# A change to a kernel

A Trainium2 kernel in raw Bass. Each change is traced through the code before it is run; then its result is given, and at the end why.

## The inputs

From the reference program:

~~~python
kernel_name = 'mk_flamingo_gated_d4_seqx_r8_9e8736'
~~~

The reference program's inputs, by name, type and shape:

~~~text
x: float32 [16, 64, 128]
ctx_1024: float32 [16, 64, 128]
itok_BxS_8_8191: int32 [16, 64]
itok_BxS2_1_8191: int32 [16, 64]
mask_BxSxS2_if1: int32 [16, 64, 64]
mask_BxS2_bk0: bool [16, 64]
g_xattn: float32 [4]
g_ffn: float32 [4]
L0_xattn_W: float32 [128, 256]
L0_xattn_b: float32 [128]
L0_ffn_Wq: float32 [128, 256]
L0_ffn_bq: float32 [256]
L0_ffn_bn_gamma: float32 [32]
L0_ffn_bn_beta: float32 [32]
L0_ffn_sub_key0: float32 [32, 16]
L0_ffn_sub_key1: float32 [32, 16]
L0_ffn_expert_down: float32 [128, 128]
L0_ffn_expert_up: float32 [128, 128]
L1_xattn_W_q: float32 [128, 128]
L1_xattn_W_k: float32 [128, 128]
L1_xattn_W_v: float32 [128, 128]
L1_xattn_W_o: float32 [128, 128]
L1_ffn_rW1: float32 [64, 128]
L1_ffn_rb1: float32 [64]
L1_ffn_ln_g: float32 [64]
L1_ffn_ln_b: float32 [64]
L1_ffn_rW2: float32 [8, 64]
L1_ffn_rb2: float32 [8]
L1_ffn_qW: float32 [8, 128, 128]
L1_ffn_qb: float32 [8, 128]
L1_ffn_kW: float32 [8, 128, 128]
L1_ffn_kb: float32 [8, 128]
L1_ffn_vW: float32 [8, 128, 128]
L1_ffn_vb: float32 [8, 128]
L1_ffn_oW: float32 [8, 128, 128]
L1_ffn_ob: float32 [8, 128]
L2_xattn_Wq: float32 [128, 128]
L2_xattn_Wk: float32 [128, 128]
L2_xattn_Wv: float32 [128, 128]
L2_xattn_Wo: float32 [128, 128]
L2_ffn_gate_w: float32 [16, 128]
L2_ffn_w1: float32 [16, 64, 128]
L2_ffn_w3: float32 [16, 64, 128]
L2_ffn_w2: float32 [16, 128, 64]
L2_ffn_sw1: float32 [64, 128]
L2_ffn_sw3: float32 [64, 128]
L2_ffn_sw2: float32 [128, 64]
L3_xattn_ln_x_g: float32 [128]
L3_xattn_ln_x_b: float32 [128]
L3_xattn_ln_l_g: float32 [128]
L3_xattn_ln_l_b: float32 [128]
L3_xattn_q_gamma: float32 [64]
L3_xattn_k_gamma: float32 [64]
L3_xattn_W_q: float32 [128, 128]
L3_xattn_W_kv: float32 [128, 256]
L3_xattn_W_out: float32 [128, 128]
L3_xattn_b_out: float32 [128]
L3_ffn_fast_b: float32 [16, 16]
L3_ffn_w_fc: float32 [512, 128]
L3_ffn_w_proj: float32 [128, 512]
L3_ffn_u: float32 [512, 16]
L3_ffn_v: float32 [16, 128]
L3_ffn_gate: float32 []
~~~

## The kernel

This version passes the check below. Parts that the changes do not touch are left out, as marked.

~~~python
from contextlib import ExitStack
import numpy as np
import concourse.bass as bass
from concourse import mybir
F32 = mybir.dt.float32
I32 = mybir.dt.int32
BF16 = mybir.dt.bfloat16
ACT = mybir.ActivationFunctionType
ALU = mybir.AluOpType
AX = mybir.AxisListType
P = 128
BATCH, SEQ, DIM = 16, 64, 128
TOKENS = BATCH * SEQ
TILES = TOKENS // P
HEADS, HEAD_DIM = 16, 8
HALF = 512
PK_HEADS, PK_KEYS, PK_TOP = 8, 32, 4
PK_EXPERTS = 128
PK_GROUPS = 2 * PK_HEADS
PK_FAR = PK_EXPERTS // PK_KEYS
# ... lines 21 to 26 left out
CHUNKS = HIDDEN // P
EPS = 1e-5
MASKED = -1e30
# ... lines 30 to 33 left out
POOL_HEADS = 12
# ... lines 35 to 58 left out
def build(nc, d_x, d_ctx, d_ctxt, d_pack, d_gates, d_qpos, d_kpos, d_mask, d_keep, d_out):
    ctx = ExitStack()
    with ctx:
        def sb(name, cols, dt=F32):
            return ctx.enter_context(nc.sbuf_tensor(name, [P, cols], dt))
        def sem(name):
            return ctx.enter_context(nc.semaphore(name))
        bank = [ctx.enter_context(nc.psum_tensor(f"bank{i}", [P, HALF], F32)) for i in range(8)]
        pack = sb("pack", PACK_COLS)
        def W(name, a=0, n=None, rows=P):
            at, width = OFFSET[name]
            return pack[0:rows, at + a:at + a + (width if n is None else n)]
        X = sb("X", TOKENS)
        H = sb("H", TOKENS)
        HT = sb("HT", TOKENS)
        CT = sb("ctxT", TOKENS)
        KBD = sb("KBD", RING_K * 2 * HEADS * SEQ)
        SCR = sb("scratch", 16384)
        VM = sb("VM", RING_V * 2 * PAIRS_H * V_COLS)
        QT = sb("QT", RING_Q * P)
        KT = sb("KT", RING_Q * P)
        PB = sb("probs", 2 * HEADS * SEQ)
        PTB = sb("probsT", 2 * HEADS * SEQ)
        OTB = sb("heads_outT", 2 * P)
        gates_in = sb("gates_in", 8)
        gate = sb("gate", 8)
# ... lines 85 to 90 left out
        qposf = sb("qposf", TILES)
        kpos = PB[:, 0:TILES * SEQ].bitcast(I32)
        mask = PB[:, TILES * SEQ:2 * TILES * SEQ].bitcast(I32)
        ND = QT[:, 0:TILES * SEQ]
        MADD = QT[:, TILES * SEQ:2 * TILES * SEQ]
        small = sb("small", 512)
# ... lines 97 to 101 left out
        Xt = X[:, :].rearrange("p (t d) -> p t d", t=TILES)
# ... lines 103 to 108 left out
        ident = W("ident")
# ... lines 110 to 117 left out
        gate_ready = sem("gate_ready")
# ... lines 119 to 126 left out
        class Order:
            def __init__(self, eng, own):
                self.eng, self.sem, self.n = eng, own, 0
            def mark(self, ins):
                ins.then_inc(self.sem, 1)
                self.n += 1
            def settle(self):
                self.eng.wait_ge(self.sem, self.n)
            def link(self, ins):
                self.mark(ins)
                self.settle()
# ... lines 138 to 141 left out
        def norm_vector(v, order, src, dst, n, meanwhile=None):
# ... lines 143 to 151 left out
            for j in range(2):
                v.wait_ge(std_ready, 2 * n + j + 1)
                order.link(v.reciprocal(rstd[:, 4 * j:4 * j + 4], rstd[:, 4 * j:4 * j + 4]))
                for t in range(4 * j, 4 * j + 4):
                    v.tensor_scalar(dst(t), src(t), MV[:, t, 0:1], rstd[:, t:t + 1], ALU.subtract, ALU.mult)\
# ... lines 157 to 162 left out
        def turn_tensor(pe, src, norm_n, banks=(0, 1)):
            for t in range(TILES):
                pe.wait_ge(normed, TILES * norm_n + t + 1)
                ins = pe.transpose(bank[banks[t // 4]][:, P * (t % 4):P * (t % 4) + P], src(t), ident)
                if t % 4 == 3:
                    ins.then_inc(turned, 1)
        def turn_scalar(a, n, banks=(0, 1)):
            for j in range(2):
                a.wait_ge(turned, 2 * n + j + 1)
                a.copy(HT[:, HALF * j:HALF * j + HALF], bank[banks[j]][:, :]).then_inc(ht_ready, 1)
        def x_tile(t):
            return Xt[:, t, :]
        def h_tile(t):
            return Ht[:, t, :]
        def ht(t, n=1):
            return HT[:, P * t:P * (t + n)]
        def add_to_x(v, k, half, src):
            xs = X[:, HALF * half:HALF * half + HALF]
            return v.scalar_tensor_tensor(xs, src, gate[:, k:k + 1], xs, ALU.mult, ALU.add)
        CS = small[:, 0:BATCH]
        CSB = SCR[:, 0:TOKENS]
        def l0x_vector(v, o):
            v.wait_ge(in_x, 16)
            norm_vector(v, o, x_tile, h_tile, 0, meanwhile=lambda: context_mean_vector(v, o))
            v.wait_ge(gate_ready, 1)
            for j in range(2):
                v.wait_ge(l0_out, j + 1)
                add_to_x(v, 0, j, bank[2 + j][:, :])
        def context_mean_vector(v, o):
            v.wait_ge(in_ctx, 16)
            o.link(v.tensor_reduce(CS, CT[:, :].rearrange("p (b s) -> p b s", b=BATCH), AX.X, ALU.add))
            v.tensor_scalar(CSB.rearrange("p (b s) -> p b s", b=BATCH),
                            CS[:, :, None].to_broadcast([P, BATCH, SEQ]), 1.0 / SEQ, None, ALU.mult)\
                .then_inc(ctx_mean, 1)
        def four_rows(pe, k, name, width=P, n=4):
            row = W("rows", row_at[name], width, rows=1)[:, None, :].to_broadcast([1, n, width])
# ... lines 199 to 207 left out
                pe.matmul(bank[2 + t // 4][:, P * (t % 4):P * (t % 4) + P], CSB[:, P * t:P * t + P], W("w2t"),
                          start=False, stop=False)
            for t in range(TILES):
                pe.wait_ge(ht_ready, t // 4 + 1)
                ins = pe.matmul(bank[2 + t // 4][:, P * (t % 4):P * (t % 4) + P], ht(t), W("w1t"),
                                start=False, stop=(t % 4 == 3))
                if t % 4 == 3:
                    ins.then_inc(l0_out, 1)
# ... lines 216 to 238 stand in the diff
        pk_q, pk_qa = sem("pk_q"), sem("pk_qa")
# ... lines 240 to 258 stand in the diff
        def l0f_spread_keys_vector(v, o):
            v.wait_ge(pk_keyr, 1)
            o.link(v.reciprocal(knorm, knorm))
            shape = [P, 4, 2 * PK_KEYS]
            v.tensor_tensor(keybd.rearrange("p (h k) -> p h k", h=4), W("pk_keys").rearrange("p (h k) -> p h k", h=4),
                            knorm[:, None, :].to_broadcast(shape), ALU.mult).then_inc(pk_keys, 1)
        def l0f_vector(v, o):
# ... lines 266 to 269 left out
            for a_ in range(2):
                for j in range(2):
                    v.wait_ge(pk_qa, 2 * a_ + j + 1)
                    o.mark(v.bn_stats(st[:, 2 * a_ + j, :], qa[:, a_, HALF * j:HALF * j + HALF]))
            o.settle()
            for a_ in range(2):
                o.mark(v.bn_aggr(agg[:, a_, :], st[:, 2 * a_:2 * a_ + 2, :].rearrange("p a c -> p (a c)")))
            o.settle()
            msq = pkst[:, 28:30]
            o.link(v.tensor_tensor(msq, agg[:, :, 0], agg[:, :, 0], ALU.mult))
            v.tensor_tensor(agg[:, :, 1], agg[:, :, 1], msq, ALU.add).then_inc(pk_rowstat, 1)
            v.wait_ge(pk_stat, 1)
# ... lines 282 to 285 left out
            o.link(v.tensor_tensor(qvar, stat[:, 1:2], mean2, ALU.subtract))
            v.tensor_scalar(pkst[:, 34:35], qvar, EPS, None, ALU.add).then_inc(pk_qvar, 1)
            v.wait_ge(pk_qrstd, 1)
            scale, shift = pkst[:, 36:37], pkst[:, 37:38]
            o.link(v.reciprocal(pkst[:, 35:36], pkst[:, 35:36]))
            o.link(v.tensor_tensor(scale, pkst[:, 35:36], W("pk_gamma"), ALU.mult))
            o.link(v.tensor_tensor(pkst[:, 38:39], stat[:, 0:1], scale, ALU.mult))
            o.link(v.tensor_tensor(shift, W("pk_beta"), pkst[:, 38:39], ALU.subtract))
            for a_ in range(2):
                v.tensor_scalar(qn[:, a_, :], qa[:, a_, :], scale, shift, ALU.mult, ALU.add).then_inc(pk_qn, 1)
            l0f_spread_keys_vector(v, o)
            v.wait_ge(pk_norm2, 1)
# ... lines 298 to 349 stand in the diff
            for a_ in range(2):
                for j in range(2):
# ... lines 352 to 357 stand in the diff
            for a_ in range(2):
                ins = pe.matmul(bank[2][:, 0:2], W("pk_mean"), agg[:, a_, :], start=(a_ == 0), stop=(a_ == 1))
            ins.then_inc(pk_stat, 1)
            for a_ in range(2):
                pe.wait_ge(pk_sq, a_ + 1)
            for j in range(2):
                for a_ in range(2):
                    at = 64 * j + 32 * a_
                    ins = pe.matmul(bank[3][at:at + 32, :], W("pk_group"), sq[:, a_, HALF * j:HALF * j + HALF],
                                    start=True, stop=True)
            ins.then_inc(pk_norm2, 1)
            pe.wait_ge(pk_qvar, 1)
            pe.wait_ge(pk_n2, 1)
            for c in range(4):
                ins = pe.transpose(bank[2][:, P * c:P * c + P], n2[:, P * c:P * c + P], ident)
# ... lines 373 to 403 stand in the diff
            for a_ in range(2):
                for j in range(2):
# ... lines 406 to 447 stand in the diff
        a_t, a_r = sem("a_t"), sem("a_r")
        a_norm = [sem("a_norm_pool"), sem("a_norm_vector")]
# ... lines 450 to 456 stand in the diff
            def __init__(self, first, gate_k, wq, wk, wv, wo, rope=False, biased=False, keys=None):
                self.first, self.n, self.gate_k = first, TILES, gate_k
                self.wq, self.wk, self.wv, self.wo = wq, wk, wv, wo
                self.rope, self.biased, self.keys = rope, biased, keys
        spread_keys = SCR[:, 0:8192].rearrange("p (u b h k) -> p u b h k", u=RING_K, b=2, h=HEADS)
        cross1 = Attention(0, 2, "a1_q", "a1_k", "a1_v", "a1_o", biased=True, keys=spread_keys)
        cross2 = Attention(TILES, 4, None, None, "a2_v", "a2_o", rope=True, keys=KBDu)
        bias1 = KBD[:, :].rearrange("p (t h k) -> p t h k", t=TILES, h=HEADS)
        S_BANK, PT_BANK, O_BANK, PJ_BANK, Y_BANK = (0, 1), (2, 3), 4, (5, 6), 7
        def attend_tensor(pe, A):
            for s in range(A.n + lead_out + 1):
                i = s - lead_t
                if 0 <= i < A.n:
                    g = A.first + i
                    for half in range(2):
# ... lines 472 to 474 left out
                        for j in range(4):
                            at = 1024 * (g % 2) + HALF * half + P * j
                            ins = pe.transpose(bank[PT_BANK[half]][:, P * j:P * j + P], PB[:, at:at + P], ident)
                        ins.then_inc(a_t, 1)
                i = s - lead_s
                if 0 <= i < A.n:
                    g = A.first + i
# ... lines 482 to 488 left out
                    for half in range(2):
                        if g > 0:
                            pe.wait_ge(a_sub, 2 * (g - 1) + half + 1)
                        if A.biased:
                            pe.matmul(bank[S_BANK[half]][:, :], ident,
                                      bias1[:, i, 8 * half:8 * half + 8, :].rearrange("p h k -> p (h k)"),
# ... lines 495 to 502 left out
                if 0 <= i < A.n:
                    g = A.first + i
# ... lines 505 to 509 left out
                    for b in range(2):
                        for j in (0, 2, 4, 6, 1, 3, 5, 7):
                            at = 1024 * (g % 2) + P * j + SEQ * b
                            ins = pe.matmul(bank[O_BANK][V_COLS * (j // 2):V_COLS * (j // 2 + 1), SEQ * b:SEQ * b + SEQ],
                                            VMu[:, g % RING_V, b, j, :], PTB[:, at:at + SEQ],
# ... lines 515 to 517 left out
                if i < A.n:
                    g, t = A.first + i, i
# ... lines 520 to 540 left out
        def attend_scalar(a, A):
            for s in range(A.n + lead_pv + 1):
                i = s - 1
                if 0 <= i < A.n:
# ... lines 545 to 547 left out
                    if not A.rope:
# ... lines 549 to 552 left out
                        a.mul(QT[:, q0:q0 + P], pj[:, P:2 * P], SCALE8).then_inc(a_q, 1)
# ... lines 554 to 573 left out
                if 0 <= i < A.n:
                    g = A.first + i
                    for half in range(2):
# ... lines 577 to 580 left out
                        a.copy(PTB[:, at:at + HALF], bank[PT_BANK[half]][:, :]).then_inc(a_pt[half], 1)
# ... lines 582 to 589 left out
                if 0 <= i < A.n:
                    g = A.first + i
                    for half in range(2):
                        a.wait_ge(a_sub, 2 * g + half + 1)
                        at = 1024 * (g % 2) + HALF * half
                        a.activation(PB[:, at:at + HALF], PB[:, at:at + HALF], ACT.Exp).then_inc(a_exp, 1)
        def attend_vector(v, o, A):
            for s in range(lead_s, A.n + lead_out + 2):
                i = s - lead_n
                if 0 <= i < A.n:
# ... lines 600 to 604 left out
                    for half in range(2):
                        v.wait_ge(a_exp, 2 * g + half + 1)
                        v.tensor_reduce(sums[half], probs[:, 8 * half:8 * half + 8], AX.X, ALU.add)\
                            .then_inc(a_sum, 1)
                    for half in range(2):
                        v.wait_ge(a_sum, 2 * g + half + 1)
                        if A.biased:
                            o.link(v.tensor_scalar(sums[half], sums[half], 1.0, None, ALU.add))
                        v.reciprocal(sums[half], sums[half]).then_inc(a_inv, 1)
# ... lines 614 to 616 left out
                    v.scalar_tensor_tensor(probs[:, 8:16], probs[:, 8:16], gated,
                                           sums[1][:, :, None].to_broadcast([P, 8, SEQ]), ALU.mult, ALU.mult)\
                        .then_inc(a_norm[1], 1)
                i = s - lead_out - 1
                if 0 <= i < A.n:
                    g, t = A.first + i, i
                    v.wait_ge(a_out, g + 1)
                    v.scalar_tensor_tensor(Xt[:, t, :], bank[Y_BANK][:, 0:P], gate[:, A.gate_k:A.gate_k + 1],
                                           Xt[:, t, :], ALU.mult, ALU.add).then_inc(a_x, 1)
                i = s - lead_s
                if 0 <= i < A.n:
                    g = A.first + i
# ... lines 629 to 634 left out
                    for half, (probs, scores, m) in enumerate(parts):
                        v.wait_ge(a_s, 2 * g + half + 1)
                        v.tensor_reduce(m, scores, AX.X, ALU.max).then_inc(a_max, 1)
                    if g >= 2:
                        v.wait_ge(a_t, 2 * (g - 1))
                    for half, (probs, scores, m) in enumerate(parts):
                        v.wait_ge(a_max, 2 * g + half + 1)
                        v.tensor_tensor(probs, scores, m[:, :, None].to_broadcast([P, 8, SEQ]),
                                        ALU.subtract).then_inc(a_sub, 1)
        def attend_pool(gp, A):
            for s in range(A.n + lead_n):
                i = s - 1
                if 0 <= i < A.n:
                    g = A.first + i
# ... lines 649 to 655 left out
                    shape = [P, 2, POOL_HEADS, SEQ]
                    gp.tensor_tensor(A.keys[:, g % RING_K, :, 0:POOL_HEADS, :], keys[:, :, None, :].to_broadcast(shape),
                                     W("head_rows", 0, POOL_HEADS)[:, None, :, None].to_broadcast(shape), ALU.mult)\
                        .then_inc(a_kbd[0], 1)
                i = s - lead_n
                if 0 <= i < A.n:
                    g = A.first + i
# ... lines 663 to 665 left out
                    r = rsum[:, 8 * (g % 2):8 * (g % 2) + 8]
                    gp.tensor_tensor(probs, probs, r[:, :, None].to_broadcast([P, 8, SEQ]), ALU.mult)\
                        .then_inc(a_norm[0], 1)
        def l1x_vector(v, o):
            norm_vector(v, o, x_tile, h_tile, 2)
            attend_vector(v, o, cross1)
        def l1x_pool(g):
            attend_pool(g, cross1)
# ... lines 674 to 686 stand in the diff
        def pick(v, o, logits, n, top, sub_sem, exp_sem, out, buf):
            lt, et, mt = (x.rearrange("p (t e) -> p t e", t=TILES) for x in buf[0:3])
            m8t = buf[3].rearrange("p (t e) -> p t e", t=TILES)
            o.link(v.tensor_copy(lt, logits))
            for t in range(TILES):
                o.mark(v.max(m8t[:, t, :], lt[:, t, :]))
            o.settle()
            o.mark(v.tensor_tensor(mt, lt, m8t[:, :, top - 1:top].to_broadcast([P, TILES, n]), ALU.is_ge))
            v.tensor_tensor(et, lt, m8t[:, :, 0:1].to_broadcast([P, TILES, n]), ALU.subtract).then_inc(sub_sem, 1)
            v.wait_ge(exp_sem, 1)
            o.settle()
            o.link(v.tensor_tensor(mt, mt, et, ALU.mult))
            o.link(v.tensor_reduce(rsum[:, 0:TILES], mt, AX.X, ALU.add))
            o.link(v.reciprocal(rsum[:, TILES:2 * TILES], rsum[:, 0:TILES]))
            return v.tensor_tensor(out, mt, rsum[:, TILES:2 * TILES, None].to_broadcast([P, TILES, n]), ALU.mult)
# ... lines 702 to 709 left out
        vbd = SCR[:, 0:8192].rearrange("p (r b h c) -> p r b h c", r=2, b=4, h=PAIRS_H)
        qx = SCR[:, 8192:16384].rearrange("p (r h b c) -> p r h b c", r=2, h=PAIRS_H, b=4)
        pick_t = PB[:, :].rearrange("p (s t) -> p s t", s=2)
        ohx = PTB[:, :].rearrange("p (s t c) -> p s t c", s=2, t=TILES)
        pair_p = (KT[:, 0:HALF], KT[:, HALF:2 * HALF], P2[:, :])
        pair_pt = (PTB[:, 0:HALF], PTB[:, HALF:2 * HALF])
        pair_o = (PTB[:, 2 * HALF:3 * HALF], PTB[:, 3 * HALF:4 * HALF])
# ... lines 717 to 721 left out
        lt, top0, top1, first_at = small[:, 0:64], small[:, 64:72], small[:, 72:80], small[:, 80:88]
        gap, g_first, g_second = small[:, 88:96], small[:, 96:104], small[:, 104:112]
        eq, pri = small[:, 128:192], small[:, 192:256]
        oh = (small[:, 256:320], small[:, 320:384])
        go = (small[:, 384:448], small[:, 448:512])
        pair_w = (small[:, 0:64], small[:, 64:128])
# ... lines 728 to 731 left out
        QUARTER_PIECES = 2 * PAIRS_H + 4
# ... lines 733 to 736 left out
        def pieces_of(u, part):
            first = QUARTER_PIECES * (u // 8 + 1)
            if first >= len(pieces):
                return range(0)
            k = 2 * (u % 8) + part
            return range(first + QUARTER_PIECES * k // 16, first + QUARTER_PIECES * (k + 1) // 16)
# ... lines 743 to 793 left out
        def choose_vector(v, o):
# ... lines 795 to 797 left out
            for s_, top in enumerate((top0, top1)):
                o.link(v.tensor_reduce(top, by_expert(lt), AX.X, ALU.max))
                if s_ == 1:
                    v.tensor_tensor(gap, top1, top0, ALU.subtract).then_inc(r_sub, 1)
# ... lines 802 to 821 left out
            v.tensor_tensor(GATES[:, :], go[0], go[1], ALU.add).then_inc(r_gates, 1)
        def l1f_vector(v, o):
# ... lines 824 to 832 left out
            for s in range(UNITS + 4):
                u = s
                if u < UNITS:
                    m = rowmax[:, 8 * (u % 2):8 * (u % 2) + 8]
                    scores = bank[u % 2][:, :].rearrange("p (h k) -> p h k", h=8)
# ... lines 838 to 846 left out
                if s >= 7 and (s - 7) % 4 == 0:
                    t = (s - 7) // 4
                    v.wait_ge(m_y, t + 1)
                    v.scalar_tensor_tensor(Xt[:, t, :], bank[7][:, 2 * P:3 * P], gate[:, 3:4], Xt[:, t, :],
                                           ALU.mult, ALU.add).then_inc(m_x, 1)
# ... lines 852 to 989 left out
        def l1f_scalar(a):
# ... lines 991 to 999 left out
            for j in range(2):
                a.wait_ge(r_turned, j + 2)
                a.activation(r1t[:, HALF * j:HALF * j + HALF], bank[j][0:AE_HID, :], ACT.Relu,
                             bias=W("r_b", rows=AE_HID), scale=W("r_g", rows=AE_HID)).then_inc(r_relu, 1)
# ... lines 1004 to 1006 left out
            a.activation(gap, gap, ACT.Exp).then_inc(r_exp, 1)
# ... lines 1008 to 1016 left out
            for s in range(UNITS + 3):
# ... lines 1018 to 1024 left out
                if u < UNITS:
# ... lines 1026 to 1028 left out
                    a.activation(pair_p[u % 3], pair_p[u % 3], ACT.Exp).then_inc(m_exp, 1)
# ... lines 1030 to 1061 left out
        def l2x_vector(v, o):
            norm_vector(v, o, x_tile, h_tile, 5)
            for r in range(4):
# ... lines 1065 to 1069 left out
                shape = [P, 8, SEQ]
# ... lines 1071 to 1075 left out
                v.tensor_tensor(by_batch(t_sin[:, at:at + HALF]), by_batch(bank[3 + 2 * (r % 2)][:, :]),
                                W(f"sin{src}")[:, None, :].to_broadcast(shape), ALU.mult).then_inc(rp_b, 1)
# ... lines 1078 to 1099 left out
        def expert_rows_vector(v, o):
# ... lines 1101 to 1104 left out
            v.tensor_copy(pick_three.rearrange("p (r c) -> p r c", c=SEQ),
                          flg[:, 0:FE, None].to_broadcast([P, FE, SEQ])).then_inc(f_w, 1)
        def l2f_vector(v, o):
# ... lines 1108 to 1118 left out
            for r in range(2 * PAIRS):
# ... lines 1120 to 1124 left out
                g_ = dst if shared else gated[:, at:at + HALF]
                ins = v.tensor_tensor(g_, bank[2 + r % 2][:, :], silu[:, at:at + HALF], ALU.mult)
                ins.then_inc(f_gated, 1)
                if not shared:
                    v.wait_ge(f_gated, r + 1)
                    v.tensor_tensor(dst, bank[4 + r % 2][:, :], g_, ALU.mult).then_inc(f_act, 1)
# ... lines 1131 to 1173 left out
        def l2f_scalar(a):
# ... lines 1175 to 1177 left out
            a.activation(fle, fle, ACT.Exp).then_inc(f_exp, 1)
# ... lines 1179 to 1218 left out
        def latent_mask_vector(v, o):
# ... lines 1220 to 1222 left out
            v.tensor_scalar(mask3[:, :, 0:SEQ], keep.rearrange("p (t k) -> p t k", t=TILES), 0.0, MASKED,
                            ALU.is_equal, ALU.mult).then_inc(l_mask, 1)
            o.mark(v.memset(vv[:, :, :, L_DIM:L_DIM + 1], 1.0))
        def l3x_vector(v, o):
# ... lines 1227 to 1242 left out
            v.reciprocal(rr, rr).then_inc(l_inv, 1)
# ... lines 1244 to 1250 left out
            for r in range(4):
# ... lines 1252 to 1256 left out
                v.tensor_tensor(p3[:, h, 4 * part:4 * part + 4, :], s3, m[:, :, None].to_broadcast([P, 4, KEYS]),
                                ALU.subtract).then_inc(l_sub, 1)
            for t in range(TILES):
# ... lines 1260 to 1263 left out
                v.tensor_tensor(on3[:, P * t:P * t + P].rearrange("p (h d) -> p h d", h=L_HEADS), o3[:, :, 0:L_DIM],
                                r_[:, :, None].to_broadcast([P, L_HEADS, L_DIM]), ALU.mult).then_inc(l_on, 1)
# ... lines 1266 to 1268 left out
        def l3x_pool(g):
# ... lines 1270 to 1275 left out
            g.tensor_tensor(x, x, rr[:, 0:16, None].to_broadcast([P, 16, L_DIM]), ALU.mult).then_inc(l_qkn, 1)
# ... lines 1277 to 1351 left out
        def l3x_scalar(a):
# ... lines 1353 to 1355 left out
            for n in (1, 0):
                for j in range(2):
                    a.wait_ge(turned, 2 * (7 - n) + j + 1)
                    g_, b_ = (W("l_g"), W("l_b")) if n == 0 else (W("x_g"), W("x_b"))
                    dst = cat_t[:, 8 * j:8 * j + 8, SEQ * (1 - n):SEQ * (2 - n)]
                    a.activation(dst, bank[2 * n + j][:, :].rearrange("p (b s) -> p b s", b=8), ACT.Identity,
                                 bias=b_, scale=g_).then_inc(l_cat, 1)
# ... lines 1363 to 1375 left out
            a.activation(rr[:, 0:16], ssc[:, 0:16], ACT.Sqrt, scale=float(L_DIM)).then_inc(l_rn, 1)
# ... lines 1377 to 1388 left out
            for r in range(4):
# ... lines 1390 to 1392 left out
                a.activation(pp[:, at:at + HALF], pp[:, at:at + HALF], ACT.Exp).then_inc(l_exp, 1)
# ... lines 1394 to 1417 left out
        def l3f_weights_vector(v, o):
# ... lines 1419 to 1428 left out
            shape = [P, CHUNKS, P]
# ... lines 1430 to 1436 left out
        def l3f_vector(v, o):
# ... lines 1438 to 1444 left out
            for j in range(2):
                v.wait_ge(b_y, j + 1)
                add_to_x(v, 7, j, bank[6 + j][:, :]).then_inc(final_x, 1)
# ... lines 1448 to 1459 left out
        def l3f_tensor(pe):
            turn_tensor(pe, h_tile, 10)
            for r in range(2 * CHUNKS):
# ... lines 1463 to 1467 left out
                pe.matmul(out[:, :], weff[:, P * c:P * c + P], HT[:, HALF * half:HALF * half + HALF],
# ... lines 1469 to 1498 left out
        def _(sp):
# ... lines 1500 to 1502 left out
            sp.dma_start(Xt, d_x.rearrange("(t p) d -> p t d", p=P)).then_inc(in_x, 16)
# ... lines 1504 to 1508 left out
            sp.dma_start(kpos[:, :], d_kpos).then_inc(in_small, 16)
            sp.dma_start(mask[:, :], d_mask).then_inc(in_small, 16)
            for g in range(2, len(GROUPS)):
                load_pack(g)
            for k in range(8):
# ... lines 1514 to 1516 left out
                if k == 7:
                    for j in range(2):
                        sp.wait_ge(final_x, j + 1)
                        sp.dma_start(d_out.rearrange("(t p) d -> p t d", p=P)[:, 4 * j:4 * j + 4],
                                     Xt[:, 4 * j:4 * j + 4]).then_inc(out_stored, 16)
                for g in first_use.get(k + 1, ()):
                    sp.wait_ge(in_pack[g], 16)
                end_layer(sp, k)
            sp.wait_ge(out_stored, 32)
        @block.gpsimd
        def _(g):
# ... lines 1528 to 1533 stand in the diff
                    l1x_pool(g)
                elif k == 3:
                    l1f_pool(g)
                elif k == 4:
                    l2x_pool(g)
                elif k == 6:
                    l3x_pool(g)
                end_layer(g, k)
        @block.scalar
        def _(a):
            for k in range(8):
                if k == 0:
# ... lines 1546 to 1549 left out
                    a.activation(gate[:, :], gates_in[:, :], ACT.Tanh).then_inc(gate_ready, 1)
# ... lines 1551 to 1614 left out
def lay_out(i):
# ... lines 1616 to 1716 left out
    kpos = np.repeat(f["itok_BxS2_1_8191"][:, None, :], SEQ, axis=1)
# ... lines 1718 to 1726 left out
        "kpos": by_tile(kpos.astype(np.int32)),
        "mask": by_tile(f["mask_BxSxS2_if1"].astype(np.int32)),
# ... lines 1729 to 1742 left out
~~~

## The check

Each version is built for the chip and then run in the instruction-level simulator with its race detector on. The run must end, and the outputs must be finite and agree with the reference within bounds. A version can fail by a data race, a semaphore race, a deadlock, NaN or inf, wrong values, a read of memory that it has not written, or a refusal by the build. The simulator fills memory that was never written with NaN and refuses most reads of bytes that still belong to an earlier tile.

## Change 1, to the kernel above

~~~diff
--- before.py
+++ after.py
@@ -216,23 +216,28 @@
         qa = SCR[:, 0:2048].rearrange("p (a t) -> p a t", a=2)
         qn = SCR[:, 2048:4096].rearrange("p (a t) -> p a t", a=2)
         sq = SCR[:, 4096:6144].rearrange("p (a t) -> p a t", a=2)
-        sc = SCR[:, 6144:10240].rearrange("p (t g k) -> p t g k", t=TILES, g=PK_GROUPS)
-        mk = SCR[:, 10240:14336].rearrange("p (t g k) -> p t g k", t=TILES, g=PK_GROUPS)
-        pw = SCR[:, 14336:16384].rearrange("p (b h i k) -> p b h i k", b=2, h=PK_HEADS, i=PK_FAR)
-        gelu_t = SCR[:, 0:1024]
-        wg = SCR[:, 2048:3072]
-        wexp = SCR[:, 3072:4096].rearrange("p (t e) -> p t e", t=TILES)
+        gelu_t = SCR[:, 6144:7168]
+        wg = SCR[:, 7168:7168 + 2 * P].rearrange("p (b t) -> p b t", b=2)
+        ex1 = SCR[:, 7424:7936].rearrange("p (b h k) -> p b h k", b=2, h=PK_HEADS)
+        mk1 = SCR[:, 7936:8448].rearrange("p (b h k) -> p b h k", b=2, h=PK_HEADS)
+        second = SCR[:, 8448:8960].rearrange("p (b h k) -> p b h k", b=2, h=PK_HEADS)
+        pw = SCR[:, 8960:11008].rearrange("p (b h i k) -> p b h i k", b=2, h=PK_HEADS, i=PK_FAR)
+        far = PTB[:, 1600:1600 + TILES * PK_KEYS].rearrange("p (t k) -> p t k", t=TILES)
+        TOPS, NEARS = PK_GROUPS * PK_TOP, PK_HEADS * PK_FAR
+        sx = PTB[:, 1856:2048].rearrange("p (b n) -> p b n", b=2)
+        ex = PTB[:, 256:448].rearrange("p (b n) -> p b n", b=2)
         keybd = PTB[:, 576:576 + 2 * P]
         keysq = PTB[:, 832:832 + 2 * P]
         pkst = small[:, 0:64]
         n2 = PTB[:, 1088:1088 + HALF]
         rn = small[:, 192:320]
-        top8 = small[:, 320:448]
-        totals = small[:, 448:464]
-        rtot = small[:, 464:480]
-        rem = small[:, 480:488]
-        near = small[:, 488:496]
-        farw = small[:, 496:504]
+        top8 = (small[:, 320:448], small[:, 64:192])
+        rn_p = bank[3][:, 0:P]
+        mk0 = bank[3][:, 128:192].rearrange("p (b h i) -> p b h i", b=2, h=PK_HEADS)
+        totals, rtot = bank[3][:, 192:208], bank[3][:, 208:224]
+        near0 = bank[3][:, 224:256].rearrange("p (h i) -> p h i", h=PK_HEADS)
+        near_sum, near, rem = bank[3][:, 256:264], bank[3][:, 264:272], bank[3][:, 272:280]
+        SCORE_BANK, UP_BANK = (4, 5, 6), (2, 7)
         p0n = PTB[:, 0:TILES * PK_HEADS * PK_FAR]
         p0nt = p0n[:, :].rearrange("p (t h i) -> p t h i", t=TILES, h=PK_HEADS)
         knorm = PTB[:, 512:512 + 2 * PK_KEYS]
@@ -240,19 +245,20 @@
         pk_keys, pk_keysum, pk_keyr = sem("pk_keys"), sem("pk_keysum"), sem("pk_keyr")
         pk_rowstat, pk_stat, pk_qvar, pk_qrstd = sem("pk_rowstat"), sem("pk_stat"), sem("pk_qvar"), sem("pk_qrstd")
         pk_qn, pk_sq, pk_score, pk_norm2 = sem("pk_qn"), sem("pk_sq"), sem("pk_score"), sem("pk_norm2")
-        pk_n2, pk_rn, pk_sc, pk_exp = sem("pk_n2"), sem("pk_rn"), sem("pk_sc"), sem("pk_exp")
-        pk_p0, pk_pw, pk_w, pk_wt, pk_wg = sem("pk_p0"), sem("pk_pw"), sem("pk_w"), sem("pk_wt"), sem("pk_wg")
+        pk_n2, pk_rn, pk_sx, pk_exp = sem("pk_n2"), sem("pk_rn"), sem("pk_sx"), sem("pk_exp")
+        pk_p0, pk_pw, pk_far, pk_wg = sem("pk_p0"), sem("pk_pw"), sem("pk_far"), sem("pk_wg")
         pk_eh, pk_gelu, pk_out, pk_pwread = sem("pk_eh"), sem("pk_gelu"), sem("pk_out"), sem("pk_pwread")
-        pk_n2t = sem("pk_n2t")
+        pk_n2t, pk_x, pk_second = sem("pk_n2t"), sem("pk_x"), sem("pk_second")
         pk_mask, pk_chosen = sem("pk_mask"), sem("pk_chosen")
         def l0f_ahead_vector(v, o):
             v.tensor_tensor(keysq, W("pk_keys"), W("pk_keys"), ALU.mult).then_inc(pk_keys, 1)
             v.wait_ge(in_small, 16 * 3)
             o.link(v.tensor_copy(qposf[:, :], qpos[:, :]))
-            for t in range(TILES):
-                o.mark(v.tensor_scalar(ND[:, SEQ * t:SEQ * t + SEQ], kpos[:, SEQ * t:SEQ * t + SEQ],
-                                       qposf[:, t:t + 1], None, ALU.subtract))
-            o.mark(v.tensor_scalar(MADD[:, :], mask, 0.0, MASKED, ALU.is_equal, ALU.mult))
+            o.link(v.tensor_scalar(MADD[:, :], mask, 0.0, MASKED, ALU.is_equal, ALU.mult))
+            for t in range(TILES):
+                here = slice(SEQ * t, SEQ * t + SEQ)
+                v.scalar_tensor_tensor(ND[:, here], kpos[:, here], qposf[:, t:t + 1], MADD[:, here],
+                                       ALU.subtract, ALU.add)
         def l0f_keys_vector(v, o):
             v.wait_ge(pk_keysum, 1)
             v.tensor_scalar(knorm, bank[2][:, 0:2 * PK_KEYS], 1e-24, None, ALU.max).then_inc(pk_keys, 1)
@@ -298,52 +304,74 @@
             v.tensor_scalar(n2, bank[3][:, :], 1e-24, None, ALU.max).then_inc(pk_n2, 1)
             v.wait_ge(pk_rn, 2)
             o.link(v.reciprocal(rn, rn))
-            rng = rn.rearrange("p (t g) -> p t g", t=TILES)
-            fourth = top8.rearrange("p (g k) -> p g k", g=PK_GROUPS)[:, :, PK_TOP - 1:PK_TOP]
-            for step in range(TILES + 2):
+            v.tensor_copy(rn_p, rn).then_inc(pk_rn, 1)
+            v.wait_ge(pk_rn, 3)
+            rng = rn_p.rearrange("p (t g) -> p t g", t=TILES)
+            for step in range(TILES + 4):
                 t = step
                 if t < TILES:
+                    raw = bank[SCORE_BANK[t % 3]][:, :].rearrange("p (g k) -> p g k", g=PK_GROUPS)
+                    raw0, raw1 = (raw.rearrange("p (h c) k -> p h c k", c=2)[:, :, c] for c in range(2))
+                    top = top8[t % 2].rearrange("p (g k) -> p g k", g=PK_GROUPS)
+                    fourth = top.rearrange("p (h c) k -> p h c k", c=2)[:, :, :, PK_TOP - 1:PK_TOP]
                     v.wait_ge(pk_score, t + 1)
-                    v.tensor_tensor(sc[:, t], bank[4 + t % 4][:, :].rearrange("p (g k) -> p g k", g=PK_GROUPS),
-                                    rng[:, t, :, None].to_broadcast([P, PK_GROUPS, PK_KEYS]), ALU.mult)\
-                        .then_inc(pk_sc, 1)
-                    v.wait_ge(pk_sc, t + 1)
                     for g_ in range(PK_GROUPS):
-                        o.mark(v.max(top8[:, 8 * g_:8 * g_ + 8], sc[:, t, g_, :]))
+                        o.mark(v.max(top[:, g_, :], raw[:, g_, :]))
+                    if t >= 2:
+                        v.wait_ge(pk_exp, t - 1)
                     o.settle()
-                    v.tensor_tensor(mk[:, t], sc[:, t], fourth.to_broadcast([P, PK_GROUPS, PK_KEYS]), ALU.is_ge)\
-                        .then_inc(pk_mask, 1)
+                    v.tensor_tensor(sx[:, t % 2, 0:TOPS].rearrange("p (g k) -> p g k", g=PK_GROUPS),
+                                    top[:, :, 0:PK_TOP], rng[:, t, :, None].to_broadcast([P, PK_GROUPS, PK_TOP]),
+                                    ALU.mult).then_inc(pk_sx, 1)
+                    v.tensor_tensor(sx[:, t % 2, TOPS:TOPS + NEARS].rearrange("p (h i) -> p h i", h=PK_HEADS),
+                                    raw0[:, :, 0:PK_FAR], rng[:, t, :].rearrange("p (h c) -> p h c", c=2)[:, :, 0:1]
+                                    .to_broadcast([P, PK_HEADS, PK_FAR]), ALU.mult).then_inc(pk_sx, 1)
+                    o.mark(v.tensor_tensor(mk0[:, t % 2], raw0[:, :, 0:PK_FAR],
+                                           fourth[:, :, 0].to_broadcast([P, PK_HEADS, PK_FAR]), ALU.is_ge))
+                    if t >= 2:
+                        v.wait_ge(pk_second, t - 1)
+                    v.tensor_tensor(mk1[:, t % 2], raw1, fourth[:, :, 1].to_broadcast([P, PK_HEADS, PK_KEYS]),
+                                    ALU.is_ge).then_inc(pk_mask, 1)
                 t = step - 1
                 if 0 <= t < TILES:
-                    v.wait_ge(pk_chosen, t + 1)
-                    first = mk[:, t].rearrange("p (h c) k -> p h c k", c=2)[:, :, 0, :]
-                    o.mark(v.tensor_reduce(totals, mk[:, t], AX.X, ALU.add))
-                    o.mark(v.tensor_reduce(rem, first[:, :, PK_FAR:PK_KEYS], AX.X, ALU.add))
+                    v.wait_ge(pk_exp, t + 1)
+                    o.mark(v.tensor_tensor(near0, mk0[:, t % 2], ex[:, t % 2, TOPS:TOPS + NEARS]
+                                           .rearrange("p (h i) -> p h i", h=PK_HEADS), ALU.mult))
+                    o.mark(v.tensor_reduce(totals, ex[:, t % 2, 0:TOPS].rearrange("p (g k) -> p g k", g=PK_GROUPS),
+                                           AX.X, ALU.add))
                     o.settle()
-                    o.link(v.reciprocal(rtot, totals))
-                    rt = rtot.rearrange("p (h c) -> p h c", c=2)
+                    o.mark(v.reciprocal(rtot, totals))
+                    o.mark(v.tensor_reduce(near_sum, near0, AX.X, ALU.add))
+                    o.settle()
+                    rt, tt = (x.rearrange("p (h c) -> p h c", c=2) for x in (rtot, totals))
                     o.mark(v.tensor_tensor(near, rt[:, :, 0], rt[:, :, 1], ALU.mult))
+                    o.mark(v.tensor_tensor(rem, tt[:, :, 0], near_sum, ALU.subtract))
+                    o.settle()
                     o.mark(v.tensor_tensor(rem, rem, rt[:, :, 0], ALU.mult))
+                    v.tensor_tensor(p0nt[:, t], near0, near[:, :, None].to_broadcast([P, PK_HEADS, PK_FAR]),
+                                    ALU.mult).then_inc(pk_p0, 1)
                     o.settle()
-                    v.tensor_tensor(p0nt[:, t], first[:, :, 0:PK_FAR],
-                                    near[:, :, None].to_broadcast([P, PK_HEADS, PK_FAR]), ALU.mult).then_inc(pk_p0, 1)
-                    o.mark(v.tensor_reduce(farw[:, t:t + 1], rem, AX.X, ALU.add))
-                t = step - 2
+                    v.tensor_reduce(far[:, t, PK_KEYS - 1:PK_KEYS], rem, AX.X, ALU.add).then_inc(pk_far, 1)
+                    v.wait_ge(pk_p0, t + 1)
+                    v.wait_ge(pk_far, t + 1)
+                t = step - 3
                 if 0 <= t < TILES:
-                    v.wait_ge(pk_pw, t + 1)
-                    v.tensor_reduce(wexp[:, t, :], pw[:, t % 2].rearrange("p h i k -> p (i k) h"), AX.X, ALU.add)\
-                        .then_inc(pk_pwread, 1)
                     v.wait_ge(pk_pwread, t + 1)
-                    last = wexp[:, t, PK_EXPERTS - 1:PK_EXPERTS]
-                    v.tensor_tensor(last, last, farw[:, t:t + 1], ALU.add).then_inc(pk_w, 1)
-            for j in range(2):
-                v.wait_ge(pk_wt, j + 1)
-                v.wait_ge(pk_gelu, j + 1)
-                v.tensor_tensor(wg[:, HALF * j:HALF * j + HALF], bank[j][:, :],
-                                gelu_t[:, HALF * j:HALF * j + HALF], ALU.mult).then_inc(pk_wg, 1)
-            for j in range(2):
-                v.wait_ge(pk_out, j + 1)
-                add_to_x(v, 1, j, bank[4 + j][:, :])
+                    if t == 0:
+                        v.wait_ge(pk_gelu, 2)
+                    if t >= 2:
+                        v.wait_ge(pk_out, t - 1)
+                    v.tensor_tensor(wg[:, t % 2], bank[t % 2][:, 0:P], gelu_t[:, P * t:P * t + P], ALU.mult)\
+                        .then_inc(pk_wg, 1)
+                t = step - 4
+                if 0 <= t < TILES:
+                    peer_to_x(v, t)
+        def peer_to_x(v, t):
+            if t == 0:
+                v.wait_ge(gate_ready, 1)
+            v.wait_ge(pk_out, t + 1)
+            v.scalar_tensor_tensor(Xt[:, t, :], bank[UP_BANK[t % 2]][:, 0:P], gate[:, 1:2], Xt[:, t, :],
+                                   ALU.mult, ALU.add).then_inc(pk_x, 1)
         def l0f_tensor(pe):
             pe.wait_ge(pk_keys, 1)
             pe.matmul(bank[2][:, 0:2 * P], W("ones"), keysq, start=True, stop=True).then_inc(pk_keysum, 1)
@@ -352,6 +380,9 @@
                     pe.wait_ge(ht_ready, 2 * 1 + j + 1)
                     pe.matmul(bank[4 + 2 * a_ + j][:, :], W("pk_wq", P * a_, P), HT[:, HALF * j:HALF * j + HALF],
                               start=True, stop=True).then_inc(pk_q, 1)
+            for j in range(2):
+                pe.matmul(bank[j][:, :], W("pk_down"), HT[:, HALF * j:HALF * j + HALF],
+                          start=True, stop=True).then_inc(pk_eh, 1)
             pe.wait_ge(pk_keys, 2)
             pe.wait_ge(pk_rowstat, 1)
             agg = pkst[:, 24:28].rearrange("p (a c) -> p a c", a=2)
@@ -373,31 +404,41 @@
             ins.then_inc(pk_n2t, 1)
             pe.wait_ge(pk_qa, 4)
             pe.wait_ge(pk_keys, 3)
-            for t in range(TILES):
-                if t >= 4:
-                    pe.wait_ge(pk_sc, t - 3)
+            def scores(t):
+                if t >= 3:
+                    pe.wait_ge(pk_mask, t - 2)
+                    pe.wait_ge(pk_chosen, t - 2)
                 for a_ in range(2):
-                    ins = pe.matmul(bank[4 + t % 4][:, 2 * P * a_:2 * P * a_ + 2 * P], qn[:, a_, P * t:P * t + P],
-                                    keybd, start=True, stop=True)
+                    ins = pe.matmul(bank[SCORE_BANK[t % 3]][:, 2 * P * a_:2 * P * a_ + 2 * P],
+                                    qn[:, a_, P * t:P * t + P], keybd, start=True, stop=True)
                 ins.then_inc(pk_score, 1)
-            pe.wait_ge(pk_stat, 1)
-            for j in range(2):
-                if j == 0:
-                    pe.wait_ge(pk_rn, 2)
-                pe.matmul(bank[2 + j][:, :], W("pk_down"), HT[:, HALF * j:HALF * j + HALF],
-                          start=True, stop=True).then_inc(pk_eh, 1)
-            for t in range(TILES):
-                pe.wait_ge(pk_w, t + 1)
-                ins = pe.transpose(bank[t // 4][:, P * (t % 4):P * (t % 4) + P], wexp[:, t, :], ident)
-                if t % 4 == 3:
-                    ins.then_inc(pk_wt, 1)
-            pe.wait_ge(pk_sc, TILES)
-            for t in range(TILES):
-                pe.wait_ge(pk_wg, t // 4 + 1)
-                ins = pe.matmul(bank[4 + t // 4][:, P * (t % 4):P * (t % 4) + P], wg[:, P * t:P * t + P], W("pk_up"),
-                                start=True, stop=True)
-                if t % 4 == 3:
-                    ins.then_inc(pk_out, 1)
+            def up(t):
+                pe.wait_ge(pk_wg, t + 1)
+                if t >= 2:
+                    pe.wait_ge(pk_x, t - 1)
+                pe.matmul(bank[UP_BANK[t % 2]][:, 0:P], wg[:, t % 2], W("pk_up"), start=True, stop=True)\
+                    .then_inc(pk_out, 1)
+            for t in range(3):
+                scores(t)
+            pe.wait_ge(pk_gelu, 2)
+            pe.wait_ge(pk_rn, 2)
+            for t in range(TILES):
+                if t + 3 < TILES:
+                    scores(t + 3)
+                if t >= 2:
+                    pe.wait_ge(pk_wg, t - 1)
+                out = bank[t % 2][:, 0:P]
+                pe.wait_ge(pk_pw, t + 1)
+                for h in range(PK_HEADS):
+                    if h == PK_HEADS - 1:
+                        pe.wait_ge(pk_far, t + 1)
+                        pe.matmul(out[P - PK_KEYS:P, :], far[:, t, :], ident, start=False, stop=False)
+                    ins = pe.matmul(out, pw[:, t % 2, h].rearrange("p i k -> p (i k)"), ident,
+                                    start=(h == 0), stop=(h == PK_HEADS - 1))
+                ins.then_inc(pk_pwread, 1)
+                if t >= 1:
+                    up(t - 1)
+            up(TILES - 1)
         def l0f_scalar(a):
             a.wait_ge(pk_keys, 2)
             a.activation(knorm, knorm, ACT.Sqrt).then_inc(pk_keyr, 1)
@@ -406,42 +447,52 @@
                     a.wait_ge(pk_q, 2 * a_ + j + 1)
                     a.activation(qa[:, a_, HALF * j:HALF * j + HALF], bank[4 + 2 * a_ + j][:, :], ACT.Identity,
                                  bias=W("pk_bq", a_, 1)).then_inc(pk_qa, 1)
-            position_bias_scalar(a, range(0, 5))
+            for j in range(2):
+                a.wait_ge(pk_eh, j + 1)
+                a.activation(gelu_t[:, HALF * j:HALF * j + HALF], bank[j][:, :], ACT.Gelu).then_inc(pk_gelu, 1)
             a.wait_ge(pk_qvar, 1)
             a.activation(pkst[:, 35:36], pkst[:, 34:35], ACT.Sqrt).then_inc(pk_qrstd, 1)
             for a_ in range(2):
                 a.wait_ge(pk_qn, a_ + 1)
                 a.activation(sq[:, a_, :], qn[:, a_, :], ACT.Square).then_inc(pk_sq, 1)
-            position_bias_scalar(a, range(5, 13))
             a.wait_ge(pk_n2t, 1)
             for j in range(2):
                 src = bank[2][:, :].rearrange("p (c j a g) -> p j c a g", c=4, j=2, a=2)[:, j, :, :, 0:8]
                 a.activation(rn[:, 64 * j:64 * j + 64].rearrange("p (c a g) -> p c a g", c=4, a=2), src, ACT.Sqrt)\
                     .then_inc(pk_rn, 1)
-            position_bias_scalar(a, range(13, HEADS))
-            for t in range(TILES):
-                a.wait_ge(pk_mask, t + 1)
-                a.activation(sc[:, t], sc[:, t], ACT.Exp).then_inc(pk_exp, 1)
-            for j in range(2):
-                a.wait_ge(pk_eh, j + 1)
-                a.activation(gelu_t[:, HALF * j:HALF * j + HALF], bank[2 + j][:, :], ACT.Gelu).then_inc(pk_gelu, 1)
+            a.wait_ge(pk_rn, 3)
+            for t in range(TILES):
+                raw = bank[SCORE_BANK[t % 3]][:, :].rearrange("p (h c k) -> p h c k", h=PK_HEADS, c=2)
+                a.wait_ge(pk_score, t + 1)
+                if t >= 2:
+                    a.wait_ge(pk_second, t - 1)
+                for h in range(PK_HEADS):
+                    at = PK_GROUPS * t + 2 * h + 1
+                    ins = a.activation(ex1[:, t % 2, h, :], raw[:, h, 1, :], ACT.Exp, scale=rn[:, at:at + 1])
+                ins.then_inc(pk_chosen, 1)
+                a.wait_ge(pk_sx, 2 * t + 2)
+                if t >= 2:
+                    a.wait_ge(pk_far, t - 1)
+                a.activation(ex[:, t % 2], sx[:, t % 2], ACT.Exp).then_inc(pk_exp, 1)
+                position_bias_scalar(a, range(2 * t, 2 * t + 2))
         def l0f_pool(g):
-            g.wait_ge(a_sloped, 1)
             for step in range(TILES + 1):
                 t = step
                 if t < TILES:
-                    g.wait_ge(pk_exp, t + 1)
-                    g.tensor_tensor(mk[:, t], mk[:, t], sc[:, t], ALU.mult).then_inc(pk_chosen, 1)
+                    g.wait_ge(pk_mask, t + 1)
+                    g.wait_ge(pk_chosen, t + 1)
+                    if t >= 2:
+                        g.wait_ge(pk_pw, t - 1)
+                    g.tensor_tensor(second[:, t % 2], mk1[:, t % 2], ex1[:, t % 2], ALU.mult).then_inc(pk_second, 1)
                 t = step - 1
                 if 0 <= t < TILES:
                     g.wait_ge(pk_p0, t + 1)
+                    g.wait_ge(pk_second, t + 1)
                     if t >= 2:
                         g.wait_ge(pk_pwread, t - 1)
-                    second = mk[:, t].rearrange("p (h c) k -> p h c k", c=2)[:, :, 1, :]
                     shape = [P, PK_HEADS, PK_FAR, PK_KEYS]
                     g.tensor_tensor(pw[:, t % 2], p0nt[:, t][:, :, :, None].to_broadcast(shape),
-                                    second[:, :, None, :].to_broadcast(shape), ALU.mult).then_inc(pk_pw, 1)
-                    position_mask_pool(g, t)
+                                    second[:, t % 2][:, :, None, :].to_broadcast(shape), ALU.mult).then_inc(pk_pw, 1)
         a_proj, a_q, a_k, a_v = sem("a_proj"), sem("a_q"), sem("a_k"), sem("a_v")
         a_kbd = [sem("a_kbd_pool"), sem("a_kbd_scalar")]
         a_s, a_sub, a_exp = sem("a_s"), sem("a_sub"), sem("a_exp")
@@ -450,7 +501,6 @@
         a_sum, a_inv, a_max = sem("a_sum"), sem("a_inv"), sem("a_max")
         a_pt = [sem("a_pt0"), sem("a_pt1")]
         a_pv, a_ots, a_out, a_x = sem("a_pv"), sem("a_ots"), sem("a_out"), sem("a_x")
-        a_sloped = sem("a_sloped")
         rope_q, rope_k = sem("rope_q"), sem("rope_k")
         lead_s, lead_n, lead_t, lead_pv, lead_out = 2, 3, 4, 5, 6
         class Attention:
@@ -674,13 +724,8 @@
         bias_heads = bias1.rearrange("p t h k -> p h t k")
         def position_bias_scalar(a, heads):
             for h in heads:
-                ins = a.mul(bias_heads[:, h], ND.rearrange("p (t k) -> p t k", t=TILES),
+                a.mul(bias_heads[:, h], ND.rearrange("p (t k) -> p t k", t=TILES),
                             float(np.float32((2.0 ** (-8.0 / HEADS)) ** (h + 1))))
-            if HEADS - 1 in heads:
-                ins.then_inc(a_sloped, 1)
-        def position_mask_pool(g, t):
-            g.tensor_tensor(bias1[:, t], bias1[:, t],
-                            MADD[:, SEQ * t:SEQ * t + SEQ][:, None, :].to_broadcast([P, HEADS, SEQ]), ALU.add)
         r_h, r_turned, r_relu, r_logits, r_sub, r_exp = (sem("r_h"), sem("r_turned"), sem("r_relu"), sem("r_logits"),
                                                          sem("r_sub"), sem("r_exp"))
         r_gates, r_gt, r_ready = sem("r_gates"), sem("r_gt"), sem("r_ready")
@@ -1528,6 +1573,7 @@
             for k in range(8):
                 if k == 0:
                     g.memset(VM[:, :], 0.0)
+                    g.memset(far.rearrange("p t k -> p (t k)"), 0.0)
                 elif k == 1:
                     l0f_pool(g)
                 elif k == 2:
~~~

### Trace

1. Hunks in order.
 - Layout: drops `sc`, `mk`, `wexp`. Places `gelu_t`, `wg`, `ex1`, `mk1`, `second`, `pw` in `SCR[6144:11008]`; `far`, `sx`, `ex` in `PTB`; two `top8` in `small`; `rn_p`, `mk0`, `totals`, `rtot`, `near0`, `near_sum`, `near`, `rem` in bank 3. Scores use banks 4, 5, 6; up uses 2 and 7.
 - Semaphores: `pk_sx`, `pk_far`, `pk_x`, `pk_second` replace `pk_sc`, `pk_w`, `pk_wt`, `a_sloped`.
 - `l0f_ahead_vector`: the mask is folded into `ND`.
 - Vector loop: `TILES + 4` steps, `peer_to_x` per tile.
 - TensorE: early `pk_down`, then `scores`, `pw` transposes accumulated with `far`, `up`.
 - ScalarE: early Gelu, `ex1`, `ex`, bias in slices. Pool: `second`, `pw`. `position_mask_pool` goes. Pool memsets `far` in layer 0.

2. Placement. TOPS = 16*4 = 64 and NEARS = 32, so `sx` is 2*96 = 192 columns, 1856:2048, ending at PTB's 2048. `far` is 8*32 = 256, 1600:1856; `n2` ends at 1600. `ex` is 256:448 between `p0n` (0:256) and `knorm` (512). In SCR, `sq` ends at 6144, `gelu_t` 7168, `wg` 7424, `ex1` 7936, `mk1` 8448, `second` 8960, `pw` 11008. In `small`, `top8` takes 320:448 and 64:192; `rn` is 192:320. Bank 3 views run to 280 without overlap. No collision shows.

3. `ND`. `MADD` is linked before `ND` reads it. Each `ND` write has no mark. Is it visible to ScalarE in layer 1? ScalarE reaches it only after `pk_sx`, incremented by much later VectorE instructions; the Trainium skill's PSUM page calls VectorE's queue strict FIFO and says that engine-attached updates fire on completion. Values: a masked entry becomes about -1e30 times a slope of at least 2^-8, about -4e27, finite and still dominant. The last bias slice, heads 14 and 15, is read in layer 2 past `end_layer`, whose body is left out.

4. Early `pk_down` writes banks 0 and 1. Their earlier readers are the `turn_scalar` copies, and TensorE has waited `ht_ready` for both halves. Gelu reads them; `pe.wait_ge(pk_gelu, 2)` precedes the first `out` in bank 0. Bank 4 to 7 projections are released by `pk_qa` 4. Bank 2 is free at `pk_rn` 2, after the square roots read it.

5. `pk_rn` gets two ScalarE increments and then one from VectorE. Can the third meet a wait for 2 early? VectorE itself waits for 2 before issuing the copy, so 3 implies both. Settled by the order.

6. Score ring. `scores(3)` rewrites bank 4 after `pk_mask` 1 and `pk_chosen` 1. VectorE reads `raw` in the maxes, the near product, `mk0` and `mk1`; `mk1` is last and carries `pk_mask`. ScalarE's last head carries `pk_chosen`. t=7 rewrites bank 5 after both reach 5, which is tile 4. Covered.

7. Double buffers. `sx` at t=2 waits `pk_exp` 1. `mk1` at t=2 waits `pk_second` 1; `ex1` does the same. `second` at t=2 waits `pk_pw` 1. `pw` at t=2 waits `pk_pwread` 1. `ex` at t=2 waits `pk_far` 1, and tile 0's `far` follows settles after the reads of `ex`. `wg` at t=2 waits `pk_out` 1; `out` at t=2 waits `pk_wg` 1; `up(2)` waits `pk_x` 1. Each matches tile t-2.

8. VectorE's small values. `mk0(0)` is marked at step 0 and read at step 1 after that step's `o.settle()`; `mk0(7)` is covered by the settles for tile 6 in step 7. `near0` is settled before its reduction, `rtot` and `near_sum` before `near` and `rem`, and both again before the products. The end waits `pk_p0` and `pk_far` protect the next tile's overwrites. `top8` at t=2 overwrites what `mk1(0)` read; the settled maxes of step 1 stand behind it.

9. Deadlock at a middle step, s=5. VectorE needs score(5), issued in TensorE's trip 2, after trip 1's `up(0)`, which needs wg(0) from step 3. exp(4) needs sx(4) from step 4 and then far(2) from step 3. pwread(2) needs pw(2), whose p0 came in step 3, and mask(3) for `second(3)`. `up(1)` needs wg(1) from step 4. Last, step 11 needs `up(7)`: wg(7) comes in step 10 and x(5) in step 9. All points backwards, so nothing cycles.

10. Values. `raw` is scaled by a positive `rn`, so the four largest are the same; column 16t+2h+1 in ScalarE matches `rng`. `totals` sums exponentials of the top four. `rem` = (total - near_sum)/total, the far mass, with rounding near 1e-7. `pw[...h]` times `ident` with start at h=0 sums heads transposed. `far` lands at partitions 96:128 after h=0 has set the bits; its column 31 is expert 127, its other columns are zeros from the Pool memset. `wg` then has experts on partitions and gives tokens by dims, as `Xt[:, t, :]` needs.

11. Legal operands? Pool touches only SCR and PTB. VectorE now has instructions with two PSUM tensor inputs: the near product (`raw0` and `rng`), `near` (`rt` twice), `rem` (`tt` and `near_sum`), `rem` times `rt`, and `p0nt` (`near0`, `near`). The Trainium skill's PSUM page says that the chip reads the second as zeros and reports no error. On silicon the weights would be wrong. The check is the simulator; nothing printed shows it modelling that or a builder refusing it. This stays open as the main risk.

12. ScalarE's `ex1` and VectorE's maxes may read one score bank at the same time; of that tile's signals both wait only `pk_score`. The same page says that such read pairs collide on the chip. For a race detector over memory contents, two reads alter nothing. Whether this check counts them is not shown; the exposure is second to step 11.

13. Weighing: buffers, semaphores, placement and arithmetic close. The two-PSUM operands and the shared reads break chip rules without a stated report from the tools. The riskiest new access otherwise is `scores(t + 3)` over a bank two engines read, closed by `pe.wait_ge(pk_mask, t - 2)` and `pe.wait_ge(pk_chosen, t - 2)`. The forecast is a pass, with a refusal or a bank conflict as the remaining chance.

Verdict before the run: it passes the check (chance of passing: 69 in 100).

### Result

The version was refused by the build.

~~~text
AssertionError: tensor_tensor: in0 and in1 cannot both be in PSUM; an instruction reads at most one non-scalar input from PSUM (copy one to SBUF first)
  line 1786, in kernel: build(nc, *args, out)
  line 1640, in build: @block.vector
  line 1647, in _: l0f_vector(v, o)
  line 326, in l0f_vector: v.tensor_tensor(sx[:, t % 2, TOPS:TOPS + NEARS].rearrange("p (h i) -> p h i", h=PK_HEADS),
~~~

## Trying a fix

Step 11 found it. The refusal at line 326, `in0 and in1 cannot both be in PSUM`, is its near product, `raw0` with `rng`. Its other four pairs need the cure too: `rn` read directly, and `rtot`, `near_sum`, `near` in the `small[:, 464:496]` columns freed.

~~~diff
--- before.py
+++ after.py
@@ -233,9 +233,8 @@
         rn = small[:, 192:320]
         top8 = (small[:, 320:448], small[:, 64:192])
-        rn_p = bank[3][:, 0:P]
         mk0 = bank[3][:, 128:192].rearrange("p (b h i) -> p b h i", b=2, h=PK_HEADS)
-        totals, rtot = bank[3][:, 192:208], bank[3][:, 208:224]
+        totals, rtot = bank[3][:, 192:208], small[:, 464:480]
         near0 = bank[3][:, 224:256].rearrange("p (h i) -> p h i", h=PK_HEADS)
-        near_sum, near, rem = bank[3][:, 256:264], bank[3][:, 264:272], bank[3][:, 272:280]
+        near_sum, near, rem = small[:, 480:488], small[:, 488:496], bank[3][:, 272:280]
         SCORE_BANK, UP_BANK = (4, 5, 6), (2, 7)
         p0n = PTB[:, 0:TILES * PK_HEADS * PK_FAR]
@@ -304,8 +303,7 @@
             v.tensor_scalar(n2, bank[3][:, :], 1e-24, None, ALU.max).then_inc(pk_n2, 1)
             v.wait_ge(pk_rn, 2)
-            o.link(v.reciprocal(rn, rn))
-            v.tensor_copy(rn_p, rn).then_inc(pk_rn, 1)
+            v.reciprocal(rn, rn).then_inc(pk_rn, 1)
             v.wait_ge(pk_rn, 3)
-            rng = rn_p.rearrange("p (t g) -> p t g", t=TILES)
+            rng = rn.rearrange("p (t g) -> p t g", t=TILES)
             for step in range(TILES + 4):
                 t = step
~~~

Each two-tensor VectorE instruction in the loop now has at most one PSUM input. The moved columns lie above both `top8` buffers, and the settles stay. `pk_rn` still reaches 3, now from the reciprocal issued after the wait for 2. The build stopped before any simulation, so a race or bank conflict over the score banks, which VectorE and ScalarE both read, may still show. A pass is more likely than not. Chance of passing: 79 in 100.

The patched version failed with a data race.

~~~text
PsumBankConflict: PSUM bank conflict (core 0): Activation READ(bank4) and the earlier DVE READ(bank4) both use PSUM bank 4, partitions 0-31, and nothing orders them: the earlier instruction is DVE instruction #95 and engine Activation is only synchronized with DVE instructions through #90. Two engines may not access one 2048-byte PSUM bank within the same 32-partition quadrant at the same time, reads included and whether or not their bytes overlap (here partitions 0-127 on DVE and 0-127 on Activation): the bank is one single-ported RAM per partition and the hardware does not arbitrate. On trn2 the NEFF runs to completion and NRT reports TRAINIUM_NC_ERROR_TYPE_PSUM_COLLISION (NRT_EXEC_COMPLETED_WITH_ERR, code 1004), a colliding read can return corrupted data and a colliding Activation or DVE write is mostly dropped; measured for every pairing of a PE write, an Activation read or write and a DVE read or write in one block, clean across quadrants and across banks. Order the two with a semaphore wait, or put them on different banks. (neuron-cc's scheduler fences such pairs, in a pass con
~~~

### A second try, on top of the first

The build refusal is gone, and a fault it hid now shows, the one step 12 ranked second. The message, cut at its end, says that Activation reads bank 4 while only ordered with DVE through #90, and DVE #95 reads it too. For bank 4, `SCORE_BANK[t % 3]` at t = 0, 3 or 6, ScalarE's `ex1` activations wait for `pk_score`, which also releases VectorE's maxes, near product, `mk0` and `mk1`; the `pk_rn` wait ends before those reads. Banks 5 and 6 have the same slip. The change's `ex1` activations reading `raw` directly brought it in. A repair must order ScalarE's reads after all of VectorE's reads of that tile; `mk1` is the last and increments `pk_mask`. Waiting there cannot cycle: `mk1` of tile t needs only earlier tiles' `pk_exp` and `pk_second`.

~~~diff
--- before.py
+++ after.py
@@ -463,4 +463,5 @@
                 raw = bank[SCORE_BANK[t % 3]][:, :].rearrange("p (h c k) -> p h c k", h=PK_HEADS, c=2)
                 a.wait_ge(pk_score, t + 1)
+                a.wait_ge(pk_mask, t + 1)
                 if t >= 2:
                     a.wait_ge(pk_second, t - 1)
~~~

ScalarE now reads a score bank only after `mk1`, VectorE's last read of it, and `scores` rewrites the bank after `pk_chosen` and `pk_mask`. Banks 0, 1, 2 and 7 pass between engines through `pk_gelu`, `pk_wg`, `pk_pwread`, `pk_out` and `pk_x`, and bank 3 is VectorE's alone in the loop. The new wait points backwards at every step. The simulation stopped early, so a later race or value error remains the risk. Chance of passing: 80 in 100.

The patched version passed the check.

The run confirms both repairs together; the patched version was not run on a chip. They cure both faults. The scale copy, `rtot`, `near_sum` and `near` leave PSUM, and `ex1` and the `ex` behind it no longer overlap VectorE's work up to `mk1`. "needs only earlier tiles' `pk_exp` and `pk_second`" is false: `mk1` also follows waits for its tile's `pk_score` and for earlier `pk_pwread`, `pk_gelu` and `pk_out`. "A repair must order ScalarE's reads after all of VectorE's reads of that tile" is too strict: the rule asks only that the two engines' reads of the bank be ordered, and the opposite order would satisfy it too.

## Why change 1 failed

A VectorE instruction may take one tensor input from PSUM. The PSUM page says so and the build enforces it. Before the change, `rn`, `totals`, `rtot`, `near` and `rem` lay in `small`.

Two engines may not use one PSUM bank in the same 32 partitions at once, reads included. Before, only VectorE read a score bank, and ScalarE worked on the copy in `sc`. No program results from the failing version.

The trace in hindsight. Step 11 found the cause of the refusal and listed all five instructions, the refused one first. It then went wrong with "The check is the simulator", which leaves out the build, and set the breach aside with "nothing printed shows it modelling that or a builder refusing it"; step 13 turned an open breach into a forecast of a pass. The statement of the check says that each version is built for the chip first, and names "a refusal by the build" as a failure.

Step 12 found the second fault too: ScalarE's `ex1` activations and VectorE read one score bank after the same `pk_score`. It discounted the pair with "two reads alter nothing". The first try's run shows that the check counts such reads. The patched version has `a.wait_ge(pk_mask, t + 1)`, which VectorE raises with its last read of that bank.

To carry over. When a change moves small VectorE temporaries or scales into PSUM, list the memory of both tensor inputs of every two-input VectorE instruction that reads them, leaving out pointer scalars. Two PSUM inputs, those of the `MATCH_VALUE_LOAD` + `FIND_INDEX_8` and `MATCH_VALUE_LOAD` + `MATCH_REPLACE_8` pairs apart, are to be counted as a refusal by the build, not as an open risk. When a second engine starts to read a PSUM bank in the same 32-partition quadrant, look for a wait, or a chain of waits, that orders the two readers; count its absence as a failure as well.
